# A change to a kernel

A Trainium2 kernel in raw Bass. Each change is traced through the code before it is run; then its result is given, and at the end why.

## The inputs

From the reference program:

~~~python
kernel_name = 'mk_early_fusion_d4_tok_img1024_r4_55c6be'
~~~

The reference program's inputs, by name, type and shape:

~~~text
x: float32 [32, 3, 96, 96]
txt: float32 [32, 32, 256]
L0_tok_W: float32 [256, 768]
L0_tok_b: float32 [256]
L0_attn_W_z: float32 [256, 256]
L0_attn_W_params: float32 [96, 256]
L0_attn_conv_w: float32 [256, 1, 4]
L0_attn_W_dt: float32 [256, 64]
L0_attn_b_dt: float32 [256]
L0_attn_A_log: float32 [256, 16]
L0_attn_D: float32 [256]
L0_attn_W_out: float32 [256, 256]
L0_ffn_Wg: float32 [256, 8]
L0_ffn_bg: float32 [8]
L0_ffn_W1: float32 [8, 256, 1024]
L0_ffn_W2: float32 [8, 1024, 256]
L0_ffn_W3: float32 [8, 256, 1024]
L1_attn_norm_w: float32 [256]
L1_attn_in_w: float32 [256, 512]
L1_attn_in_b: float32 [512]
L1_attn_conv_w: float32 [4, 256]
L1_attn_conv_b: float32 [256]
L1_attn_param_w: float32 [256, 768]
L1_attn_param_b: float32 [768]
L1_attn_skip: float32 [256]
L1_attn_out_w: float32 [256, 256]
L1_attn_out_b: float32 [256]
L1_ffn_fc1_A: float32 [64, 256, 64]
L1_ffn_fc1_B: float32 [64, 64, 1024]
L1_ffn_fc2_A: float32 [64, 1024, 64]
L1_ffn_fc2_B: float32 [64, 64, 256]
L1_ffn_fc1_logits: float32 [64]
L1_ffn_fc2_logits: float32 [64]
L2_attn_Wq: float32 [256, 256]
L2_attn_Wk: float32 [256, 256]
L2_attn_Wv: float32 [256, 256]
L2_attn_Wo: float32 [256, 256]
L2_ffn_Wg: float32 [256, 8]
L2_ffn_bg: float32 [8]
L2_ffn_We: float32 [8, 256, 256]
L2_ffn_be: float32 [8, 256]
L3_attn_Wq: float32 [256, 256]
L3_attn_Wk: float32 [64, 256]
L3_attn_Wv: float32 [64, 256]
L3_attn_Wo: float32 [256, 256]
L3_ffn_tile_sigs: float32 [8, 256]
L3_ffn_W: float32 [8, 256, 256]
L3_ffn_b: float32 [8, 256]
~~~

## The kernel

This version passes the check below. Parts that the changes do not touch are left out, as marked.

~~~python
from contextlib import ExitStack
import numpy as np
import concourse.bass as bass
from concourse import mybir
ALU = mybir.AluOpType
ACT = mybir.ActivationFunctionType
F32 = mybir.dt.float32
I32 = mybir.dt.int32
AX_X = mybir.AxisListType.X
P = 128
D = 256
HALVES = D // P
BATCH = 32
N_IMG = 36
N_TXT = 32
SEQ = N_IMG + N_TXT
TOKENS = BATCH * SEQ
TILES = TOKENS // P
CHUNK_BATCHES = [7, 7, 6, 6, 6]
CHUNKS = len(CHUNK_BATCHES)
CHUNK_B0 = [sum(CHUNK_BATCHES[:c]) for c in range(CHUNKS)]
NMAX = max(CHUNK_BATCHES) * SEQ
FAN_IN = 768
KT_TOK = FAN_IN // P
N_STATE = 16
DT_RANK = 64
CONV = 4
EXPERTS = 8
HIDDEN = 1024
HT = HIDDEN // P
# ... lines 31 to 35 left out
GROUP = 4
HEAD = 16
HPAD = 32
# ... lines 39 to 42 left out
class Banks:
# ... lines 44 to 46 left out
    def plan(self, key, freed_by):
        self.index[key] = len(self.freed)
        self.freed.append(freed_by)
    def at(self, key):
        return self.tensor[:, self.banks[self.index[key] % len(self.banks)], :]
    def wait_free(self, engine, key):
        i = self.index[key] - len(self.banks)
        if i >= 0:
            engine.wait_ge(*self.freed[i])
        return self.at(key)
def build(nc, t, out):
    with ExitStack() as ctx:
        def sb(name, shape, dt=F32):
            return ctx.enter_context(nc.sbuf_tensor(name, shape, dt))
        sems = {}
        def sem(name):
            if name not in sems:
                sems[name] = ctx.enter_context(nc.semaphore(name))
            return sems[name]
# ... lines 66 to 71 left out
        ones = sb("ones", [P, P])
        causal = sb("causal", [SEQ, SEQ])
        sq = sb("sq", [P, 2, HALVES, NMAX])
        std = sb("std", [P, 2, NMAX])
        rstd = sb("rstd", [P, 2, NMAX])
        wz = sb("wz", [P, HALVES, D])
        wpar = sb("wpar", [P, HALVES, DT_RANK + N_STATE])
        wdt = sb("wdt", [DT_RANK, D])
        wout0 = sb("wout0", [P, HALVES, D])
        conv0 = sb("conv0", [P, HALVES, CONV])
        dtb = sb("dtb", [P, HALVES])
        alog = sb("alog", [P, HALVES, N_STATE])
        a_neg = sb("a_neg", [P, HALVES, N_STATE])
# ... lines 85 to 90 stand in the diff
        w_attn = sb("w_attn", [P, 6 * HALVES * D])
        part = lambda a, n, **k: w_attn[:, a:a + n].rearrange("p (k n) -> p k n", **k)
        win1 = part(0, 4 * D, k=HALVES)
        wp1 = part(4 * D, 6 * D, k=HALVES)
        wout1 = part(10 * D, 2 * D, k=HALVES)
        vec1 = sb("vec1", [P, 2 + 4 + 8 + 2 + 6 + 2 + 2])
        wq2 = sb("wq2", [P, HALVES, D])
        wk2 = sb("wk2", [P, HALVES, D])
        wv2 = sb("wv2", [P, HALVES, D])
        wo2 = sb("wo2", [P, HALVES, D])
        wg0 = sb("wg0", [P, HALVES, EXPERTS])
        wg2 = sb("wg2", [P, HALVES, EXPERTS])
        sig3 = sb("sig3", [P, HALVES, EXPERTS])
# ... lines 104 to 125 left out
        w2c = w_late[:, HALVES * HIDDEN:].rearrange("p (k n) -> p k n", k=HT)
# ... lines 127 to 129 left out
        psum = ctx.enter_context(nc.psum_tensor("psum", [P, 8, 512], F32))
# ... lines 131 to 133 left out
            cursor[0] += n
            assert cursor[0] <= WORK - TOKENS, cursor
            return work[:, cursor[0] - n:cursor[0]]
        def full(parts=HALVES):
            return carve(parts * TOKENS).rearrange("p (m t) -> p m t", m=parts)
        cursor[0] = 0
        xp = carve(KT_TOK * BATCH * N_IMG).rearrange("p (k n) -> p k n", k=KT_TOK)
        wtok = carve(KT_TOK * D).rearrange("p (k n) -> p k n", k=KT_TOK)
        txt = carve(HALVES * BATCH * N_TXT).rearrange("p (m b t) -> p m b t", m=HALVES, t=N_TXT)
        cursor[0] = 0
        zs = full()
        u0 = full()
        dtx = full()
# ... lines 147 to 152 stand in the diff
        sp_a = sq[:, 0]
        sp_r = sq[:, 1]
        xcv0 = carve(HALVES * NMAX).rearrange("p (m n) -> p m n", m=HALVES)
        ytmp = xcv0
        cursor[0] = 0
        w13 = carve(2 * 2 * HALVES * HIDDEN).rearrange("p (r w k n) -> p r w k n", r=2, w=2, k=HALVES)
        w2 = carve(2 * HT * D).rearrange("p (r k n) -> p r k n", r=2, k=HT)
        xs = carve(2 * HALVES * NMAX).rearrange("p (r m n) -> p r m n", r=2, m=HALVES)
        hm = carve(2 * HT * NMAX).rearrange("p (r m n) -> p r m n", r=2, m=HT)
        sa = carve(2 * NMAX).rearrange("p (r n) -> p r n", r=2)
        cursor[0] = 0
        u1 = full()
        gs = full()
# ... lines 166 to 193 left out
        def chunk(c):
            return slice(CHUNK_B0[c] * SEQ, (CHUNK_B0[c] + CHUNK_BATCHES[c]) * SEQ)
        def ntok(c):
            return CHUNK_BATCHES[c] * SEQ
        def seqs(ap):
            return ap.rearrange("p (b t) -> p b t", t=SEQ)
# ... lines 200 to 205 left out
        A = Banks(psum, [0, 1, 2, 3, 4, 5])
        B = Banks(psum, [6, 7])
        pe_order = []
        def step(*what):
            pe_order.append(what)
        def plan_ln(b):
            for c in range(CHUNKS):
                A.plan(("mean", b, c), (sem("centred"), b * CHUNKS + c + 1))
                step("mean", b, c)
            for c in range(CHUNKS):
                if b == L1A:
                    A.plan(("var", b, c), (sem("rms_arg"), c + 1))
                else:
                    A.plan(("var", b, c), (sem("std_done"), b * CHUNKS + c + 1))
                step("var", b, c)
        def plan_h(key, block, c):
            for m in range(HALVES):
                A.plan((key, c, m), (h_ready, H(block + 1, c, m)))
            step(key, c)
        def plan_router(r):
            A.plan(("logits", r), (sem("logits_used"), r + 1))
            step("logits", r)
            for j in range(CHUNKS):
                A.plan(("gateT", r, j), (sem("gateT_kept"), r * CHUNKS + j + 1))
            step("gateT", r)
        def plan_gb(r, q):
            A.plan(("gb", r, q), (sem("x_gated"), 40 * r + q + 1))
            step("gb", r, q)
        for c in range(CHUNKS):
            for m in range(HALVES):
# ... lines 236 to 241 stand in the diff
        for c in range(CHUNKS):
            for m in range(HALVES):
                A.plan(("z", c, m), (sem("z_silu"), 2 * c + m + 1))
            A.plan(("par", c), (sem("par_kept"), c + 1))
            step("z", c)
        for c in range(CHUNKS):
            for m in range(HALVES):
                A.plan(("dt", c, m), (sem("dt_relu"), 2 * c + m + 1))
            step("dt", c)
        A.plan(("cb", 0), (sem("y_part"), 2))
        step("cb", 0)
        for k in range(CHUNKS * N_STATE):
            c, n = divmod(k, N_STATE)
            if n == 0:
                for m in range(HALVES):
                    B.plan(("yacc", c, m), (sem("y_gated"), 2 * c + m + 1))
            if k + 1 < CHUNKS * N_STATE:
                A.plan(("cb", k + 1), (sem("y_part"), 2 * (k + 1) + 2))
                step("cb", k + 1)
            step("yacc", k)
            if n == N_STATE - 1:
                for m in range(HALVES):
                    A.plan(("w2c", c, m), (sem("y_gated"), 2 * c + m + 1))
                step("w2c", c)
# ... lines 266 to 270 left out
        for q in range(NQ + 1):
            if q + 1 < NQ:
                plan_gb(0, q + 1)
            if q < NQ:
                for j in range(HT):
                    A.plan(("e1", q, j), (sem("e1_silu"), HT * q + j + 1))
                    A.plan(("e3", q, j), (sem("hidden"), HT * q + j + 1))
                step("e13", q)
            if q:
                e, c = divmod(q - 1, CHUNKS)
                for m in range(HALVES):
                    B.plan(("ey", q - 1, m), (h_ready, H(L1A, c, m)) if e == EXPERTS - 1
                           else (sem("h_expert"), 2 * (q - 1) + m + 1))
                step("ey", q - 1)
        plan_ln(L1A)
        for c in range(CHUNKS):
            for j in range(4):
                A.plan(("in1", c, j), (sem("in1_u"), 2 * c + j + 1) if j < 2 else (sem("in1_gate"), 2 * c + j - 1))
            step("in1", c)
        for c in range(CHUNKS):
            for j in range(6):
                A.plan(("par1", c, j), (sem("abc_done"), 6 * c + j + 1))
            step("par1", c)
# ... lines 294 to 296 left out
        for f in range(2):
            for j in range(4):
                A.plan(("comp", f, j), (sem("composed"), 4 * f + j + 1))
            step("comp", f)
        plan_ln(L1F)
        for c in range(CHUNKS + 1):
            if c < CHUNKS:
                for j in range(HT):
                    A.plan(("f1", c, j), (sem("f1_gelu"), HT * c + j + 1))
                step("f1", c)
            if c:
                for m in range(HALVES):
                    B.plan(("f2", c - 1, m), (h_ready, H(L2A, c - 1, m)))
                step("f2", c - 1)
        plan_ln(L2A)
        VP = [(CHUNK_BATCHES[c] + 1) // 2 for c in range(CHUNKS)]
        V0 = [sum(VP[:c]) for c in range(CHUNKS + 1)]
        for c in range(CHUNKS):
            for j in range(4):
                A.plan(("qk", c, j), (sem("qk_kept"), 4 * c + j + 1))
            for j in range(VP[c]):
                A.plan(("v2", c, j), (sem("v2_kept"), V0[c] + j + 1))
            step("qkv2", c)
            A.plan(("s2", c), (sem("s2_scaled"), c + 1))
            step("s2", c)
        for c in range(CHUNKS):
            A.plan(("pT2", c), (sem("pT2_kept"), c + 1))
            step("pT2", c)
            for m in range(HALVES):
                A.plan(("o2", c, m), (sem("o2_kept"), 2 * c + m + 1))
            step("o2", c)
# ... lines 328 to 330 left out
        def plan_dense(r, block):
            plan_gb(r, 0)
            for q in range(NQ):
                c, e = divmod(q, EXPERTS)
                if q + 1 < NQ:
                    plan_gb(r, q + 1)
                if e == 0:
                    for m in range(HALVES):
                        B.plan(("dy", r, c, m), (h_ready, H(block + 1, c, m)))
                step("dense", r, q)
        plan_dense(1, L2F)
        plan_ln(L3A)
        V3 = [(CHUNK_BATCHES[c] + 3) // 4 for c in range(CHUNKS)]
        V30 = [sum(V3[:c]) for c in range(CHUNKS + 1)]
        for c in range(CHUNKS):
            A.plan(("k3", c), (sem("k3_kept"), c + 1))
            for j in range(V3[c]):
                A.plan(("v3", c, j), (sem("v3_kept"), V30[c] + j + 1))
            step("kv3", c)
        def plan_s3(b):
            for j in range(GROUP):
                A.plan(("s3", b, j), (sem("s3_shifted"), GROUP * b + j + 1))
            step("s3", b)
        def plan_q3(c):
            for j in range(GROUP):
                A.plan(("q3", c, j), (sem("q3_kept"), GROUP * c + j + 1))
            step("q3", c)
        plan_q3(0)
        plan_s3(0)
        for b in range(BATCH):
            if b in CHUNK_B0 and CHUNK_B0.index(b) + 1 < CHUNKS:
                plan_q3(CHUNK_B0.index(b) + 1)
            if b + 1 < BATCH:
                plan_s3(b + 1)
            for g in range(KV_HEADS):
                A.plan(("pT3", b, g), (sem("pT3_kept"), KV_HEADS * b + g + 1))
            B.plan(("o3", b), (sem("o3_kept"), b + 1))
            step("pv3", b)
            if b + 1 == BATCH or b + 1 in CHUNK_B0:
                plan_h("out3", L3A, CHUNKS - 1 if b + 1 == BATCH else CHUNK_B0.index(b + 1) - 1)
# ... lines 371 to 373 left out
        chunk_of = [c for c in range(CHUNKS) for _ in range(CHUNK_BATCHES[c])]
# ... lines 375 to 377 left out
        def _(sp):
# ... lines 379 to 384 left out
            for dst, name in ((wz, "wz"), (wpar, "wpar"), (wdt, "wdt"), (wout0, "wout0"), (conv0, "conv0"),
                              (dtb, "dtb"), (alog, "alog"), (skip0, "skip0")):
                load(dst[:], name, "l0_loaded")
            load(a_t[DT_RANK:DT_RANK + N_STATE, 0, :], "alogT", "l0_loaded")
# ... lines 389 to 409 left out
            for i in range(2 * PRIM_TILES):
                f, kt = divmod(i, PRIM_TILES)
# ... lines 412 to 426 left out
        def _(pe):
            def product(dst, lhs, rhs, parts):
                for k in range(parts):
                    mm = pe.matmul(dst, lhs(k), rhs(k), start=(k == 0), stop=(k == parts - 1))
                return mm
            def mean(b, c):
# ... lines 433 to 436 left out
                dst = A.wait_free(pe, ("mean", b, c))
                product(dst[:, 0:ntok(c)], lambda k: mean_w[:], lambda k: h[:, k, chunk(c)],
                        HALVES).then_inc(sem("mean_done"), 1)
            def var(b, c):
                i = b * CHUNKS + c
                pe.wait_ge(sem("squared"), i + 1)
                dst = A.wait_free(pe, ("var", b, c))
                product(dst[:, 0:ntok(c)], lambda k: mean_w[:], lambda k: sq[:, i % 2, k, 0:ntok(c)],
                        HALVES).then_inc(sem("var_done"), 1)
            def into_h(key, w, rhs, c, parts=HALVES, ring=A, signal="to_h"):
# ... lines 447 to 449 left out
            def tok(c):
                if c == 0:
                    pe.wait_ge(sem("tok_loaded"), 48)
                nb, b0 = CHUNK_BATCHES[c], CHUNK_B0[c]
                for m in range(HALVES):
                    dst = A.wait_free(pe, ("tok", c, m))
                    product(dst[:, 0:nb * N_IMG], lambda k: wtok[:, k, m * P:(m + 1) * P],
                            lambda k: xp[:, k, b0 * N_IMG:(b0 + nb) * N_IMG], KT_TOK).then_inc(sem("tok_done"), 1)
            def prims():
                pe.wait_ge(sem("prim_exp"), 1)
                dst = A.wait_free(pe, ("prim_sum",))
                pe.matmul(dst[0:PRIMS, 0:2], ones[0:PRIMS, 0:PRIMS], pcol[:, :, 3], start=True,
                          stop=True).then_inc(sem("prim_sum"), 1)
# ... lines 463 to 468 stand in the diff
                pe.wait_ge(sem("normed"), c + 1)
                for m in range(HALVES):
                    dst = A.wait_free(pe, ("z", c, m))
                    product(dst[:, 0:ntok(c)], lambda k: wz[:, k, m * P:(m + 1) * P], lambda k: xn[:, k, chunk(c)],
                            HALVES).then_inc(sem("z_done"), 1)
                dst = A.wait_free(pe, ("par", c))
                product(dst[0:DT_RANK + N_STATE, 0:ntok(c)], lambda k: wpar[:, k, :], lambda k: xn[:, k, chunk(c)],
                        HALVES).then_inc(sem("par_done"), 1)
            def dt(c):
                pe.wait_ge(sem("par_kept"), c + 1)
                for m in range(HALVES):
                    dst = A.wait_free(pe, ("dt", c, m))
                    pe.matmul(dst[:, 0:ntok(c)], wdt[:, m * P:(m + 1) * P], pc[0:DT_RANK, chunk(c)], start=True,
                              stop=True).then_inc(sem("dt_done"), 1)
            def cb(k):
                c, n = divmod(k, N_STATE)
                lo, hi = DT_RANK, DT_RANK + N_STATE
                dst = A.wait_free(pe, ("cb", k))
                pe.matmul(dst[:, 0:ntok(c)], ident[lo:hi, lo + n:lo + n + 1].to_broadcast([N_STATE, P]),
                          pc[lo:hi, chunk(c)], start=True, stop=True).then_inc(sem("c_spread"), 1)
            def yacc(k):
                c, n = divmod(k, N_STATE)
                for m in range(HALVES):
                    g = 2 * k + m
                    dst = B.wait_free(pe, ("yacc", c, m)) if n == 0 else B.at(("yacc", c, m))
                    pe.wait_ge(sem("y_part"), g + 1)
                    pe.matmul(dst[:, 0:ntok(c)], ident[:], ym[:, g % 2, 0:ntok(c)], start=(n == 0),
                              stop=(n == N_STATE - 1)).then_inc(sem("y_added"), 1)
            def w2c_(c):
                if c == 0:
                    pe.wait_ge(sem("a_ready"), 1)
                lo, hi = DT_RANK, DT_RANK + N_STATE
                for m in range(HALVES):
                    dst = A.wait_free(pe, ("w2c", c, m))
# ... lines 503 to 507 left out
            def logits(r):
# ... lines 509 to 515 left out
                for i in range(TILES):
                    mm = product(dst[:, i * EXPERTS:(i + 1) * EXPERTS], lambda k: xn[:, k, i * P:(i + 1) * P],
                                 lambda k: w[:, k, :], HALVES)
                mm.then_inc(sem("logits_done"), 1)
# ... lines 520 to 526 left out
            def gb(r, q):
                e, c = divmod(q, CHUNKS) if r == 0 else divmod(q, EXPERTS)[::-1]
# ... lines 529 to 533 left out
            def e13(q):
                e, c = divmod(q, CHUNKS)
# ... lines 536 to 543 left out
            def ey(q):
                e, c = divmod(q, CHUNKS)
                pe.wait_ge(sem("hidden"), HT * (q + 1))
                for m in range(HALVES):
                    dst = B.wait_free(pe, ("ey", q, m))
# ... lines 549 to 567 left out
            def comp(f):
                banks = [A.wait_free(pe, ("comp", f, j)) for j in range(4)]
                for kt in range(PRIM_TILES):
# ... lines 571 to 574 left out
                    if f == 0:
                        for m in range(HALVES):
                            for n in range(2):
                                mm = pe.matmul(banks[2 * m + n], tile_short[:, s, m * P:(m + 1) * P],
                                               tile_long[:, s, n * 512:(n + 1) * 512], start=first_mm, stop=last_mm)
                    else:
                        for j in range(HT):
                            mm = pe.matmul(banks[j // 2][:, (j % 2) * D:(j % 2 + 1) * D],
                                           tile_long[:, s, j * P:(j + 1) * P], tile_short[:, s, :],
                                           start=first_mm and j % 2 == 0, stop=last_mm, skip_group_check=True)
                    mm.then_inc(sem("tile_used"), 1)
# ... lines 586 to 593 left out
            def f2(c):
                pe.wait_ge(sem("f1_gelu"), HT * (c + 1))
                into_h("f2", w2c, lambda k: hm1[:, c % 2, k, 0:ntok(c)], c, HT, B)
            def qkv2(c):
# ... lines 598 to 603 left out
                for j in range(VP[c]):
                    dst = A.wait_free(pe, ("v2", c, j))
                    for i in range(2 * j, min(2 * j + 2, CHUNK_BATCHES[c])):
                        b = CHUNK_B0[c] + i
                        mm = product(dst[0:SEQ, (i % 2) * D:(i % 2 + 1) * D], lambda k: xn[:, k, b * SEQ:(b + 1) * SEQ],
                                     lambda k: wv2[:, k, :], HALVES)
                    mm.then_inc(sem("v2_done"), 1)
            def s2(c):
                pe.wait_ge(sem("qk_kept"), 4 * c + 4)
                dst = A.wait_free(pe, ("s2", c))
                for i in range(CHUNK_BATCHES[c]):
                    b = CHUNK_B0[c] + i
                    mm = product(dst[0:SEQ, i * SEQ:(i + 1) * SEQ], lambda k: qk[:, k, b * SEQ:(b + 1) * SEQ],
                                 lambda k: qk[:, 2 + k, b * SEQ:(b + 1) * SEQ], HALVES)
                mm.then_inc(sem("s2_done"), 1)
            def pT2(c):
                pe.wait_ge(sem("p2_ready"), c + 1)
                dst = A.wait_free(pe, ("pT2", c))
                for i in range(CHUNK_BATCHES[c]):
# ... lines 623 to 625 left out
            def o2(c):
                pe.wait_ge(sem("pT2_kept"), c + 1)
                pe.wait_ge(sem("v2_kept"), V0[c + 1])
                for m in range(HALVES):
                    dst = A.wait_free(pe, ("o2", c, m))
                    for i in range(CHUNK_BATCHES[c]):
                        mm = pe.matmul(dst[:, i * SEQ:(i + 1) * SEQ], vb[0:SEQ, CHUNK_B0[c] + i, m * P:(m + 1) * P],
                                       pT[0:SEQ, c % 2, i * SEQ:(i + 1) * SEQ], start=True, stop=True)
                    mm.then_inc(sem("o2_done"), 1)
# ... lines 635 to 637 left out
            def dense(r, q):
                c, e = divmod(q, EXPERTS)
# ... lines 640 to 643 left out
                for m in range(HALVES):
                    dst = B.wait_free(pe, ("dy", r, c, m)) if e == 0 else B.at(("dy", r, c, m))
                    if e == 0:
                        pe.matmul(dst[:, 0:ntok(c)], bias[:, m * P:(m + 1) * P], gT[:, chunk(c)], start=True, stop=False)
                    for k in range(HALVES):
                        mm = pe.matmul(dst[:, 0:ntok(c)], w_last[:, e, k, m * P:(m + 1) * P],
                                       xs2[:, q % 2, k, 0:ntok(c)], start=False,
                                       stop=(e == EXPERTS - 1 and k == HALVES - 1))
                    if e == EXPERTS - 1:
                        mm.then_inc(sem("dense_out"), 1)
                    elif m == HALVES - 1:
                        mm.then_inc(sem("dense_used"), 1)
            def kv3(c):
# ... lines 657 to 662 left out
                for j in range(V3[c]):
                    dst = A.wait_free(pe, ("v3", c, j))
                    for i in range(4 * j, min(4 * j + 4, CHUNK_BATCHES[c])):
                        b = CHUNK_B0[c] + i
                        mm = product(dst[0:SEQ, (i % 4) * P:(i % 4 + 1) * P], lambda k: xn[:, k, b * SEQ:(b + 1) * SEQ],
                                     lambda k: wv3[:, k, :], HALVES)
                    mm.then_inc(sem("v3_done"), 1)
# ... lines 670 to 674 left out
            def s3(b):
                c = chunk_of[b]
                i = b - CHUNK_B0[c]
                pe.wait_ge(sem("q3_kept"), GROUP * (c + 1))
                pe.wait_ge(sem("k3_kept"), c + 1)
                for j in range(GROUP):
                    dst = A.wait_free(pe, ("s3", b, j))
                    pe.matmul(dst[0:SEQ, 0:KV_HEADS * SEQ], q3[:, c % 2, j, i * SEQ:(i + 1) * SEQ], kblk[:, b],
                              start=True, stop=True).then_inc(sem("s3_done"), 1)
            def pv3(b):
                c = chunk_of[b]
                pe.wait_ge(sem("p3_ready"), b + 1)
                for g in range(KV_HEADS):
                    dst = A.wait_free(pe, ("pT3", b, g))
                    for j in range(GROUP):
                        tr = pe.transpose(dst[0:SEQ, j * SEQ:(j + 1) * SEQ], p3[0:SEQ, b % 2, j, g, :],
                                          ident[0:SEQ, 0:SEQ])
                    tr.then_inc(sem("pT3_done"), 1)
                pe.wait_ge(sem("v3_kept"), V30[c + 1])
                dst = B.wait_free(pe, ("o3", b))
                for g in range(KV_HEADS):
                    pe.wait_ge(sem("pT3_kept"), KV_HEADS * b + g + 1)
                    mm = pe.matmul(dst[g * HPAD:(g + 1) * HPAD, 0:GROUP * SEQ], vb3[0:SEQ, b, g * HPAD:(g + 1) * HPAD],
                                   pT3[0:SEQ, g, :], start=True, stop=True, tile_position=(0, g * HPAD))
                mm.then_inc(sem("o3_done"), 1)
# ... lines 700 to 706 stand in the diff
                     "s3": s3, "pv3": pv3, "out3": out3}
            for name, *args in pe_order:
                steps[name](*args)
        @block.scalar
        def _(act):
            count = [0]
            def link(ins):
                count[0] += 1
                ins.then_inc(sem("act_chain"), 1)
                act.wait_ge(sem("act_chain"), count[0])
            def ln(b):
                for c in range(CHUNKS):
                    i = b * CHUNKS + c
# ... lines 720 to 722 left out
                    act.activation(sq[:, i % 2, :, 0:ntok(c)], xn[:, :, chunk(c)], ACT.Square).then_inc(sem("squared"), 1)
                for c in range(CHUNKS):
# ... lines 725 to 728 left out
                    act.activation(std[:, i % 2, 0:ntok(c)], A.at(("var", b, c))[:, 0:ntok(c)], ACT.Sqrt,
# ... lines 730 to 749 left out
            act.activation(a_t[DT_RANK:DT_RANK + N_STATE, 1, :], a_t[DT_RANK:DT_RANK + N_STATE, 0, :],
# ... lines 751 to 759 left out
            for c in range(CHUNKS):
# ... lines 761 to 764 left out
                copy(pc[0:DT_RANK + N_STATE, chunk(c)], A.at(("par", c))[0:DT_RANK + N_STATE, 0:ntok(c)], "par_kept")
                for m in range(HALVES):
                    act.wait_ge(sem("conv0"), 2 * c + m + 1)
                    act.activation(u0[:, m, chunk(c)], xcv0[:, m, 0:ntok(c)], ACT.Silu).then_inc(sem("u0_done"), 1)
            for c in range(CHUNKS):
                for m in range(HALVES):
# ... lines 771 to 773 left out
                    if g >= 2:
                        act.wait_ge(sem("dt_ready"), g - 1)
# ... lines 776 to 781 left out
            for k in range(CHUNKS * N_STATE):
                c, n = divmod(k, N_STATE)
                nb, b0 = CHUNK_BATCHES[c], CHUNK_B0[c]
                for m in range(HALVES):
                    g = 2 * k + m
                    if n == 0:
                        act.wait_ge(sem("dt_ready"), 2 * c + m + 1)
                    if g >= 2:
                        act.wait_ge(sem("scanned"), g - 1)
                    dst = a_buf[:, g % 2, 0:nb * (SEQ + 1)].rearrange("p (b t) -> p b t", t=SEQ + 1)[:, :, 1:SEQ + 1]
                    act.activation(dst, seqs(dtx[:, m, chunk(c)]), ACT.Exp, scale=a_neg[:, m, n:n + 1]).then_inc(
# ... lines 793 to 828 left out
            for f in range(2):
                act.wait_ge(sem("tile_used"), (f + 1) * PRIM_TILES)
                for j in range(4):
# ... lines 832 to 834 left out
                    else:
                        copy(w2c[:, 2 * j:2 * j + 2, :], src.rearrange("p (k n) -> p k n", k=2), "composed")
# ... lines 837 to 845 left out
            for c in range(CHUNKS):
# ... lines 847 to 849 left out
                for j in range(VP[c]):
                    n = min(2, CHUNK_BATCHES[c] - 2 * j)
                    b = CHUNK_B0[c] + 2 * j
# ... lines 853 to 872 left out
            for c in range(CHUNKS):
                act.wait_ge(sem("k3_done"), c + 1)
                src = A.at(("k3", c))
                for g in range(KV_HEADS):
                    rows = slice(g * HPAD, (g + 1) * HPAD)
                    ins = act.activation(kblk[rows, CHUNK_B0[c]:CHUNK_B0[c] + CHUNK_BATCHES[c], g, :],
                                         seqs(src[rows, 0:ntok(c)]), ACT.Copy)
                ins.then_inc(sem("k3_kept"), 1)
                for j in range(V3[c]):
                    n = min(4, CHUNK_BATCHES[c] - 4 * j)
                    b = CHUNK_B0[c] + 4 * j
# ... lines 884 to 886 left out
            def keep_q3(c):
                for j in range(GROUP):
                    act.wait_ge(sem("q3_done"), GROUP * c + j + 1)
                    if c >= 2 and j == 0:
                        act.wait_ge(sem("s3_done"), GROUP * CHUNK_B0[c - 1])
# ... lines 892 to 898 left out
            for b in range(BATCH):
                c = chunk_of[b]
                if b == CHUNK_B0[c] and c + 1 < CHUNKS:
# ... lines 902 to 910 left out
                i = b - CHUNK_B0[c]
                if i == 0 and c >= 1:
                    wait_h(act, L3F, c - 1)
                copy(oT3[:, :, i * SEQ:(i + 1) * SEQ],
                     B.at(("o3", b))[:, 0:GROUP * SEQ].rearrange("p (j t) -> p j t", j=GROUP), "o3_kept")
# ... lines 916 to 918 left out
        def _(dve):
            count = [0]
            def link(ins):
                count[0] += 1
                ins.then_inc(sem("dve_chain"), 1)
                dve.wait_ge(sem("dve_chain"), count[0])
            def ln(b):
                for c in range(CHUNKS):
                    i = b * CHUNKS + c
                    dve.wait_ge(sem("mean_done"), i + 1)
                    dve.tensor_tensor(xn[:, :, chunk(c)], h[:, :, chunk(c)],
                                      both(A.at(("mean", b, c))[:, 0:ntok(c)], ntok(c)), ALU.subtract).then_inc(
                        sem("centred"), 1)
                for c in range(CHUNKS):
# ... lines 933 to 940 left out
                    if b == L1A:
                        dve.wait_ge(sem("normed"), i + 1)
                        link(dve.tensor_tensor(r, r, r, ALU.mult))
                        dve.tensor_tensor(r, r, A.at(("var", b, c))[:, 0:n], ALU.mult).then_inc(sem("rms_arg"), 1)
# ... lines 945 to 949 left out
            to_h = [0]
            def add_h(block, key, c, ring=A, signal="to_h", bias=None):
                for m in range(HALVES):
                    to_h[0] += 1
                    dve.wait_ge(sem(signal), to_h[0])
                    dst, src = h[:, m, chunk(c)], ring.at((key, c, m))[:, 0:ntok(c)]
                    if bias is None:
                        ins = dve.tensor_tensor(dst, dst, src, ALU.add)
                    else:
                        ins = dve.scalar_tensor_tensor(dst, src, bias[:, m:m + 1], dst, ALU.add, ALU.add)
                    ins.then_inc(h_ready, 1)
            def conv(dst, src, taps, bias, signal):
                if bias is None:
                    link(dve.tensor_scalar(dst, src, taps[:, CONV - 1:CONV], None, ALU.mult))
                else:
                    link(dve.tensor_scalar(dst, src, taps[:, CONV - 1:CONV], bias, ALU.mult, ALU.add))
                d, s = seqs(dst), seqs(src)
                for k in range(1, CONV):
                    ins = dve.scalar_tensor_tensor(d[:, :, k:SEQ], s[:, :, 0:SEQ - k], taps[:, CONV - 1 - k:CONV - k],
                                                   d[:, :, k:SEQ], ALU.mult, ALU.add)
                    if k < CONV - 1:
                        link(ins)
                ins.then_inc(sem(signal), 1)
            def top1(src, dst, tmp, col):
                bc = lambda a: a.unsqueeze(2).to_broadcast([P, TILES, EXPERTS])
                link(dve.tensor_reduce(gcol[:, col], src, AX_X, ALU.max))
                link(dve.tensor_tensor(tmp, src, bc(gcol[:, col]), ALU.is_equal))
                link(dve.tensor_tensor(tmp, tmp, first[:].unsqueeze(1).to_broadcast([P, TILES, EXPERTS]), ALU.mult))
                link(dve.tensor_reduce(gcol[:, 7], tmp, AX_X, ALU.max))
                link(dve.tensor_tensor(dst, tmp, bc(gcol[:, 7]), ALU.is_equal))
            def router(r):
# ... lines 981 to 986 left out
                if r < 2:
                    bias = (bg0, bg2)[r][:].unsqueeze(1).to_broadcast([P, TILES, EXPERTS])
                    ins = dve.tensor_tensor(x, src, bias, ALU.add)
                else:
                    ins = dve.tensor_copy(x, src)
                ins.then_inc(sem("logits_used"), 1)
                dve.wait_ge(sem("logits_used"), r + 1)
                if r == 1:
                    link(dve.tensor_reduce(gcol[:, 2], x, AX_X, ALU.max))
                    dve.tensor_tensor(x, x, bc(gcol[:, 2]), ALU.subtract).then_inc(sem("router_shift"), 1)
                    dve.wait_ge(sem("router_exp"), 1)
                    link(dve.tensor_reduce(gcol[:, 2], x, AX_X, ALU.add))
# ... lines 999 to 1006 left out
                link(dve.tensor_tensor(rest, rest, x, ALU.add))
                top1(rest, oh2, tmp, 1)
                if r == 0:
                    dve.tensor_tensor(gcol[:, 2], gcol[:, 1], gcol[:, 0], ALU.subtract).then_inc(sem("top_shift"), 1)
                    dve.wait_ge(sem("top_exp"), 1)
                    link(dve.tensor_scalar(gcol[:, 4], gcol[:, 3], 1.0, None, ALU.add))
                    link(dve.reciprocal(gcol[:, 5], gcol[:, 4]))
                    link(dve.tensor_tensor(gcol[:, 6], gcol[:, 3], gcol[:, 5], ALU.mult))
                else:
                    link(dve.tensor_tensor(gcol[:, 2], gcol[:, 0], gcol[:, 1], ALU.add))
# ... lines 1017 to 1021 left out
                dve.tensor_tensor(res, oh1, oh2, ALU.add).then_inc(sem("gates"), 1)
            def gate_x(r, q, buf):
# ... lines 1024 to 1027 left out
                if r > 0 and q >= 2:
                    c2, e2 = divmod(q - 2, EXPERTS)
# ... lines 1030 to 1035 left out
            def dense(r, blk):
                gate_x(r, 0, xs2)
                for q in range(NQ):
                    if q + 1 < NQ:
                        gate_x(r, q + 1, xs2)
                    c, e = divmod(q, EXPERTS)
                    if e == EXPERTS - 1:
                        for m in range(HALVES):
                            dve.wait_ge(sem("dense_out"), HALVES * ((r - 1) * CHUNKS + c) + m + 1)
                            dve.tensor_tensor(h[:, m, chunk(c)], h[:, m, chunk(c)], B.at(("dy", r, c, m))[:, 0:ntok(c)],
                                              ALU.add).then_inc(h_ready, 1)
            dve.memset(mean_w[:], 1.0 / D)
            dve.memset(ones[:], 1.0)
            dve.memset(eps_ln[:], EPS_LN)
            dve.memset(eps_rms[:], EPS_RMS).then_inc(sem("dve_consts"), 1)
# ... lines 1051 to 1056 stand in the diff
            link(dve.tensor_tensor(w_f[:], w_f[:], a_keep[:], ALU.mult))
            link(dve.tensor_tensor(w_f[:], w_f[:], a_guard[:], ALU.add))
            link(dve.reciprocal(w_f[:], w_f[:]))
            at, gt, kt = a_t[rows, 1, :], a_t[rows, 2, :], a_t[rows, 3, :]
            link(dve.tensor_scalar(gt, at, 1e-5, None, ALU.is_lt))
            link(dve.tensor_scalar(at, at, -1.0, 1e-10, ALU.mult, ALU.add))
            link(dve.tensor_scalar(kt, gt, -1.0, 1.0, ALU.mult, ALU.add))
            link(dve.tensor_tensor(at, at, kt, ALU.mult))
            link(dve.tensor_tensor(at, at, gt, ALU.add))
            link(dve.reciprocal(at, at))
            dve.tensor_tensor(kt, at, kt, ALU.mult).then_inc(sem("a_ready"), 1)
            dve.wait_ge(sem("prim_loaded"), 7 * 16)
            for f in range(2):
# ... lines 1070 to 1073 left out
                link(dve.tensor_tensor(ptmp[:, f], ptmp[:, f], ptmp2[:, f], ALU.add))
                link(dve.tensor_reduce(pcol[:, f, 4:5], ptmp[:, f], AX_X, ALU.add))
                link(dve.tensor_scalar(pcol[:, f, 5:6], pcol[:, f, 4:5], float(TOP_PRIMS), None, ALU.is_lt))
                link(dve.tensor_reduce(pcol[:, f, 6:7], prow[:, f], AX_X, ALU.max))
                link(dve.tensor_tensor(pcol[:, f, 1:2], pcol[:, f, 0:1], pcol[:, f, 6:7], ALU.subtract))
            dve.tensor_copy(pcol[:, :, 7], pcol[:, :, 1]).then_inc(sem("prim_shift"), 1)
            dve.wait_ge(sem("prim_e"), 1)
            dve.tensor_tensor(pcol[:, :, 3], pcol[:, :, 2], pcol[:, :, 5], ALU.mult).then_inc(sem("prim_exp"), 1)
            for c in range(CHUNKS):
                nb, b0 = CHUNK_BATCHES[c], CHUNK_B0[c]
                for m in range(HALVES):
                    dve.wait_ge(sem("tok_done"), 2 * c + m + 1)
                    dve.tensor_scalar(seqs(h[:, m, chunk(c)])[:, :, 0:N_IMG],
                                      A.at(("tok", c, m))[:, 0:nb * N_IMG].rearrange("p (b t) -> p b t", t=N_IMG),
                                      tokb[:, m:m + 1], None, ALU.add).then_inc(h_ready, 1)
            ln(L0A)
            dve.wait_ge(sem("prim_sum"), 1)
            dve.reciprocal(pcol[:, :, 4], A.at(("prim_sum",))[0:PRIMS, 0:2]).then_inc(sem("prim_sum_used"), 1)
            dve.wait_ge(sem("prim_sum_used"), 1)
            link(dve.tensor_tensor(pcol[:, :, 7], pcol[:, :, 3], pcol[:, :, 4], ALU.mult))
            ptv = ptmp[:, 0, :].rearrange("p (f n) -> p f n", f=2)
            for f in range(2):
                ins = dve.tensor_scalar(ptv[:, f], pair[:], pcol[:, f, 7:8], None, ALU.mult)
            ins.then_inc(sem("prim_spread"), 1)
            for c in range(CHUNKS):
                for m in range(HALVES):
                    if c >= 1:
                        dve.wait_ge(sem("u0_done"), 2 * (c - 1) + m + 1)
                    conv(xcv0[:, m, 0:ntok(c)], xn[:, m, chunk(c)], conv0[:, m], None, "conv0")
            for c in range(CHUNKS):
                for m in range(HALVES):
                    g, n = 2 * c + m, ntok(c)
                    dve.wait_ge(sem("dt_ln"), g + 1)
                    r, l = seqs(sp_r[:, g % 2, 0:n]), seqs(sp_a[:, g % 2, 0:n])
# ... lines 1108 to 1152 stand in the diff
            def add_expert(q):
                e, c = divmod(q, CHUNKS)
                if e == 0:
                    dve.wait_ge(sem("h_plus_x"), c + 1)
                for m in range(HALVES):
                    dve.wait_ge(sem("expert_out"), 2 * q + m + 1)
                    if e:
                        dve.wait_ge(sem("h_expert"), 2 * (q - CHUNKS) + m + 1)
                    dve.tensor_tensor(h[:, m, chunk(c)], h[:, m, chunk(c)], B.at(("ey", q, m))[:, 0:ntok(c)],
                                      ALU.add).then_inc(h_ready if e == EXPERTS - 1 else sem("h_expert"), 1)
            for q in range(NQ + 1):
                if q + 1 < NQ:
                    gate_x(0, q + 1, xs)
# ... lines 1166 to 1185 left out
            for c in range(CHUNKS):
                N = ntok(c)
                for m in range(HALVES):
                    a, b, cc = (abc[:, c % 2, 2 * i + m, 0:N] for i in range(3))
# ... lines 1190 to 1193 left out
                    dve.memset(seqs(a)[:, :, 0:1], 0.0)
                    link(dve.tensor_tensor(b, b, u, ALU.mult))
                    link(dve.tensor_tensor_scan(a, a, b, 0.0, ALU.mult, ALU.add))
                    link(dve.tensor_tensor(cc, cc, a, ALU.mult))
                    link(dve.scalar_tensor_tensor(cc, u, sk1[:, m:m + 1], cc, ALU.mult, ALU.add))
# ... lines 1199 to 1205 left out
            for c in range(CHUNKS):
                add_h(L1F, "f2", c, B)
            ln(L2A)
            for c in range(CHUNKS):
                nb, N = CHUNK_BATCHES[c], ntok(c)
                s = seqs(pr[0:SEQ, c, 0:N])
# ... lines 1212 to 1214 left out
                dve.scalar_tensor_tensor(s, seqs(A.at(("s2", c))[0:SEQ, 0:N]), float(D) ** -0.5,
                                         causal[:].unsqueeze(1).to_broadcast([SEQ, nb, SEQ]), ALU.mult,
                                         ALU.add).then_inc(sem("s2_scaled"), 1)
                dve.wait_ge(sem("s2_scaled"), c + 1)
                link(dve.tensor_reduce(mx, s, AX_X, ALU.max))
                dve.tensor_tensor(s, s, bc(mx), ALU.subtract).then_inc(sem("s2_shifted"), 1)
            for c in range(CHUNKS):
                nb, N = CHUNK_BATCHES[c], ntok(c)
                s = seqs(pr[0:SEQ, c, 0:N])
# ... lines 1224 to 1226 left out
                link(dve.tensor_reduce(total, s, AX_X, ALU.add))
# ... lines 1228 to 1235 left out
            def shift3(b):
                if b >= 2:
                    dve.wait_ge(sem("pT3_done"), KV_HEADS * (b - 1))
                for j in range(GROUP):
                    dve.wait_ge(sem("s3_done"), GROUP * b + j + 1)
                    s = A.at(("s3", b, j))[0:SEQ, 0:KV_HEADS * SEQ].rearrange("p (g s) -> p g s", g=KV_HEADS)
                    mx = st3[0:SEQ, b % 2, 0, j * KV_HEADS:(j + 1) * KV_HEADS]
                    link(dve.tensor_reduce(mx, s, AX_X, ALU.max))
                    dve.tensor_tensor(p3[0:SEQ, b % 2, j], s, mx.unsqueeze(2).to_broadcast([SEQ, KV_HEADS, SEQ]),
                                      ALU.subtract).then_inc(sem("s3_shifted"), 1)
            shift3(0)
            for b in range(BATCH):
                if b in CHUNK_B0 and b:
                    add_h(L3A, "out3", CHUNK_B0.index(b) - 1)
# ... lines 1250 to 1254 left out
                link(dve.tensor_reduce(total, v, AX_X, ALU.add))
# ... lines 1256 to 1263 left out
        def _(pool):
# ... lines 1265 to 1276 left out
            for m in range(HALVES):
                ins = pool.tensor_copy(hv[:, m, :, N_IMG:SEQ], txt[:, m])
            ins.then_inc(sem("txt_placed"), 1)
            wait_h(pool, 0, CHUNKS - 1)
            pool.wait_ge(sem("txt_placed"), 1)
            for r in range(2):
                pool.memset(a_buf[:, r].rearrange("p (b t) -> p b t", t=SEQ + 1)[:, :, 0:1], 0.0)
            pool.memset(d1[:, :, :, 1:2], 0.0).then_inc(sem("edges"), 1)
            for c in range(CHUNKS):
                for m in range(HALVES):
                    d = d1[:, m, CHUNK_B0[c]:CHUNK_B0[c] + CHUNK_BATCHES[c], :]
                    u = seqs(u0[:, m, chunk(c)])
                    pool.wait_ge(sem("u0_done"), 2 * c + m + 1)
                    pool.tensor_copy(d[:, :, 0:1], u[:, :, 0:1])
                    pool.tensor_tensor(d[:, :, 2:SEQ + 1], u[:, :, 1:SEQ], u[:, :, 0:SEQ - 1], ALU.subtract).then_inc(
                        sem("steps_ready"), 1)
            def add_x(blk):
                for c in range(CHUNKS):
                    pool.wait_ge(sem("normed"), blk * CHUNKS + c + 1)
                    pool.tensor_tensor(h[:, :, chunk(c)], h[:, :, chunk(c)], xn[:, :, chunk(c)], ALU.add).then_inc(
# ... lines 1297 to 1299 left out
            for i in range(2 * PRIM_TILES):
                f, kt = divmod(i, PRIM_TILES)
# ... lines 1302 to 1321 left out
def layouts(i):
    patch = i["x"].reshape(BATCH, 3, 6, 16, 6, 16).transpose(1, 3, 5, 0, 2, 4).reshape(FAN_IN, BATCH * N_IMG)
    wpar = i["L0_attn_W_params"]
    wpar = np.concatenate([wpar[:DT_RANK], wpar[DT_RANK + N_STATE:]], 0).T
# ... lines 1326 to 1338 left out
    return {
# ... lines 1340 to 1344 left out
        "skip0": halves(i["L0_attn_D"]),
# ... lines 1346 to 1381 left out
~~~

## The check

Each version is built for the chip and then run in the instruction-level simulator with its race detector on. The run must end, and the outputs must be finite and agree with the reference within bounds. A version can fail by a data race, a semaphore race, a deadlock, NaN or inf, wrong values, a read of memory that it has not written, or a refusal by the build. The simulator fills memory that was never written with NaN and refuses most reads of bytes that still belong to an earlier tile.

## Change 1, to the kernel above

~~~diff
--- before.py
+++ after.py
@@ -85,6 +85,8 @@
         a_keep = sb("a_keep", [P, HALVES, N_STATE])
         a_guard = sb("a_guard", [P, HALVES, N_STATE])
         w_f = sb("w_f", [P, HALVES, N_STATE])
+        guarded = sb("guarded", [P, 1])
+        any_guard = sb("any_guard", [1, 1], I32)
         a_t = sb("a_t", [P, 4, D])
         skip0 = sb("skip0", [P, HALVES])
         tokb = sb("tokb", [P, HALVES])
@@ -147,6 +149,7 @@
         d1 = carve(HALVES * BATCH * (SEQ + 1)).rearrange("p (m b t) -> p m b t", m=HALVES, t=SEQ + 1)
         pc = carve(TOKENS)
         NS = max(CHUNK_BATCHES) * (SEQ + 1)
+        d_sel = sq[:].rearrange("p r m n -> p (r m n)")[:, 0:2 * NS].rearrange("p (r n) -> p r n", r=2)
         a_buf = carve(2 * NS).rearrange("p (r n) -> p r n", r=2)
         f_buf = carve(2 * NS).rearrange("p (r n) -> p r n", r=2)
         ym = carve(2 * NMAX).rearrange("p (r n) -> p r n", r=2)
@@ -236,6 +239,8 @@
                 A.plan(("tok", c, m), (h_ready, H(0, c, m)))
             step("tok", c)
         plan_ln(L0A)
+        A.plan(("guards",), (sem("guards_kept"), 1))
+        step("guards")
         A.plan(("prim_sum",), (sem("prim_sum_used"), 1))
         A.plan(("prim_w",), (sem("prim_w_kept"), 1))
         step("prims")
@@ -463,6 +468,11 @@
                 pe.wait_ge(sem("prim_spread"), 1)
                 dst = A.wait_free(pe, ("prim_w",))
                 pe.matmul(dst[:, 0:2 * PRIM_TILES], sel2[:], ptmp[:, 0, :], start=True, stop=True).then_inc(sem("prim_w"), 1)
+            def guards():
+                pe.wait_ge(sem("guards_listed"), 1)
+                dst = A.wait_free(pe, ("guards",))
+                pe.matmul(dst[0:1, 0:1], ones[:, 0:1], guarded[:], start=True, stop=True).then_inc(
+                    sem("guards_counted"), 1)
             def z(c):
                 if c == 0:
                     pe.wait_ge(sem("l0_loaded"), 9 * 16)
@@ -700,7 +710,7 @@
             def out3(c):
                 pe.wait_ge(sem("o3_kept"), CHUNK_B0[c] + CHUNK_BATCHES[c])
                 into_h("out3", wo3, lambda k: oT3[:, k, 0:ntok(c)], c, GROUP)
-            steps = {"mean": mean, "var": var, "tok": tok, "prims": prims, "z": z, "dt": dt, "cb": cb, "yacc": yacc,
+            steps = {"mean": mean, "var": var, "tok": tok, "prims": prims, "guards": guards, "z": z, "dt": dt, "cb": cb, "yacc": yacc,
                      "w2c": w2c_, "out0": out0, "logits": logits, "gateT": gateT, "gb": gb, "e13": e13, "ey": ey,
                      "in1": in1, "par1": par1, "out1": out1, "comp": comp, "f1": f1, "f2": f2, "qkv2": qkv2,
                      "s2": s2, "pT2": pT2, "o2": o2, "out2": out2, "dense": dense, "kv3": kv3, "q3": q3_,
@@ -1051,6 +1061,8 @@
             dve.wait_ge(sem("a_exp"), 1)
             rows = slice(DT_RANK, DT_RANK + N_STATE)
             link(dve.tensor_scalar(a_guard[:], a_neg[:], 1e-5, None, ALU.is_lt))
+            dve.tensor_reduce(guarded[:], a_guard[:].rearrange("p m n -> p (m n)"), AX_X, ALU.max).then_inc(
+                sem("guards_listed"), 1)
             link(dve.tensor_scalar(a_keep[:], a_guard[:], -1.0, 1.0, ALU.mult, ALU.add))
             link(dve.tensor_scalar(a_neg[:], a_neg[:], -1.0, None, ALU.mult))
             link(dve.tensor_scalar(w_f[:], a_neg[:], 1e-10, None, ALU.add))
@@ -1108,45 +1120,80 @@
                     d = seqs(dtx[:, m, chunk(c)])
                     dve.tensor_tensor(d[:, :, 1:SEQ], r[:, :, 0:SEQ - 1], l[:, :, 0:SEQ - 1], ALU.add)
                     dve.tensor_tensor(d[:, :, 0:1], r[:, :, 0:1], l[:, :, 0:1], ALU.add).then_inc(sem("dt_ready"), 1)
-            def scan(g):
+            def scan(g, general):
                 k, m = divmod(g, 2)
-                c = k // N_STATE
-                n = CHUNK_BATCHES[c] * (SEQ + 1)
-                b0 = CHUNK_B0[c]
+                c, n = divmod(k, N_STATE)
+                seq = slice(CHUNK_B0[c], CHUNK_B0[c] + CHUNK_BATCHES[c])
+                N = CHUNK_BATCHES[c] * (SEQ + 1)
+                added = d1[:, m, seq, :].rearrange("p b t -> p (b t)")
+                dve.wait_ge(sem("steps_ready"), 2 * c + m + 1)
+                if general:
+                    sel = d_sel[:, g % 2, 0:N]
+                    s3 = sel.rearrange("p (b t) -> p b t", t=SEQ + 1)
+                    d, u = seqs(dtx[:, m, chunk(c)]), seqs(u0[:, m, chunk(c)])
+                    guard, keep = a_guard[:, m, n:n + 1], a_keep[:, m, n:n + 1]
+                    if g >= 2:
+                        dve.wait_ge(sem("scanned"), g - 1)
+                    general_link(dve.memset(sel, 0.0))
+                    general_link(dve.scalar_tensor_tensor(s3[:, :, 1:2], d[:, :, 0:1], guard, u[:, :, 0:1],
+                                                          ALU.mult, ALU.mult))
+                    general_link(dve.scalar_tensor_tensor(s3[:, :, 2:SEQ + 1], d[:, :, 1:SEQ], guard,
+                                                          u[:, :, 0:SEQ - 1], ALU.mult, ALU.mult))
+                    general_link(dve.scalar_tensor_tensor(sel, added, keep, sel, ALU.mult, ALU.add))
+                    added = sel
                 dve.wait_ge(sem("decay"), g + 1)
-                dve.wait_ge(sem("steps_ready"), 2 * c + m + 1)
                 if g >= 2:
                     dve.wait_ge(sem("y_part"), g - 1)
-                dve.tensor_tensor_scan(f_buf[:, g % 2, 0:n], a_buf[:, g % 2, 0:n],
-                                       d1[:, m, b0:b0 + CHUNK_BATCHES[c], :].rearrange("p b t -> p (b t)"), 0.0,
+                dve.tensor_tensor_scan(f_buf[:, g % 2, 0:N], a_buf[:, g % 2, 0:N], added, 0.0,
                                        ALU.mult, ALU.add).then_inc(sem("scanned"), 1)
             NG = 2 * CHUNKS * N_STATE
-            scan(0)
-            for g in range(NG):
-                k, m = divmod(g, 2)
-                c, n = divmod(k, N_STATE)
-                if g + 1 < NG:
-                    scan(g + 1)
-                dve.wait_ge(sem("scanned"), g + 1)
-                dve.wait_ge(sem("c_spread"), k + 1)
-                if g >= 2:
-                    dve.wait_ge(sem("y_added"), g - 1)
-                f = f_buf[:, g % 2, 0:CHUNK_BATCHES[c] * (SEQ + 1)].rearrange("p (b t) -> p b t", t=SEQ + 1)
-                dve.scalar_tensor_tensor(seqs(ym[:, g % 2, 0:ntok(c)]), f[:, :, 1:SEQ + 1], w_f[:, m, n:n + 1],
-                                         seqs(A.at(("cb", k))[:, 0:ntok(c)]), ALU.mult, ALU.mult).then_inc(
-                    sem("y_part"), 1)
-                if n == N_STATE - 1 and m == 1:
+            def scans(general):
+                scan(0, general)
+                for g in range(NG):
+                    k, m = divmod(g, 2)
+                    c, n = divmod(k, N_STATE)
+                    if g + 1 < NG:
+                        scan(g + 1, general)
+                    dve.wait_ge(sem("scanned"), g + 1)
+                    dve.wait_ge(sem("c_spread"), k + 1)
+                    if g >= 2:
+                        dve.wait_ge(sem("y_added"), g - 1)
+                    f = f_buf[:, g % 2, 0:CHUNK_BATCHES[c] * (SEQ + 1)].rearrange("p (b t) -> p b t", t=SEQ + 1)
+                    dve.scalar_tensor_tensor(seqs(ym[:, g % 2, 0:ntok(c)]), f[:, :, 1:SEQ + 1], w_f[:, m, n:n + 1],
+                                             seqs(A.at(("cb", k))[:, 0:ntok(c)]), ALU.mult, ALU.mult).then_inc(
+                        sem("y_part"), 1)
+                    if n < N_STATE - 1 or m == 0:
+                        continue
                     for mm in range(HALVES):
                         N = ntok(c)
                         dve.wait_ge(sem("cw_done"), 2 * c + mm + 1)
                         dve.wait_ge(sem("y_added"), 2 * (c * N_STATE + N_STATE - 1) + mm + 1)
                         y = ytmp[:, mm, 0:N]
-                        link(dve.scalar_tensor_tensor(y, A.at(("w2c", c, mm))[:, 0:N], skip0[:, mm:mm + 1],
-                                                      u0[:, mm, chunk(c)], ALU.subtract, ALU.mult))
-                        link(dve.tensor_tensor(y, B.at(("yacc", c, mm))[:, 0:N], y, ALU.subtract))
+                        scan_link(dve.scalar_tensor_tensor(y, A.at(("w2c", c, mm))[:, 0:N], skip0[:, mm:mm + 1],
+                                                           u0[:, mm, chunk(c)], ALU.subtract, ALU.mult))
+                        scan_link(dve.tensor_tensor(y, B.at(("yacc", c, mm))[:, 0:N], y, ALU.subtract))
                         dve.tensor_tensor(zs[:, mm, chunk(c)], y, zs[:, mm, chunk(c)], ALU.mult).then_inc(
                             sem("y_gated"), 1)
                     add_h(L0A, "out0", c)
+            steps_seen = [0, 0]
+            def general_link(ins):
+                steps_seen[0] += 1
+                ins.then_inc(sem("general_chain"), 1)
+                dve.wait_ge(sem("general_chain"), steps_seen[0])
+            def scan_link(ins):
+                steps_seen[1] += 1
+                ins.then_inc(sem("scan_chain"), 1)
+                dve.wait_ge(sem("scan_chain"), steps_seen[1])
+            dve.wait_ge(sem("guards_counted"), 1)
+            dve.tensor_copy(any_guard[:], A.at(("guards",))[0:1, 0:1]).then_inc(sem("guards_kept"), 1)
+            dve.wait_ge(sem("guards_kept"), 1)
+            flag = dve.value_load(any_guard[0:1, 0:1], min_val=0, max_val=P)
+            before = to_h[0]
+            with dve.If(flag > 0):
+                scans(True)
+            to_h[0], steps_seen[1] = before, 0
+            with dve.Else():
+                scans(False)
             ln(L0F)
             router(0)
             gate_x(0, 0, xs)
~~~

### Trace

1. The hunks in order.
- SBUF: `guarded` [P, 1] fp32 and `any_guard` [1, 1] int32, a few bytes per partition.
- `d_sel`: a view of the first 2*NS elements of `sq`.
- Plan: `A.plan(("guards",), (sem("guards_kept"), 1))` and `step("guards")`, between `plan_ln(L0A)` and the prims.
- PE: new `guards()`, a 1x1 matmul after `guards_listed`, incrementing `guards_counted`.
- `steps`: one new entry.
- DVE, constants part: `tensor_reduce` of `a_guard` into `guarded`, incrementing `guards_listed`.
- DVE, scan part: `scan` gains a general form, the loop moves into `scans(general)`, chains `general_chain` and `scan_chain` replace `link`, and a copy from PSUM, `value_load`, `If` and `Else` are added.

2. `guarded`. `link(dve.tensor_scalar(a_guard[:], ...))` waits for `a_guard` before the reduce reads it. The reduce runs over 32 elements and writes all 128 partitions. PE waits `guards_listed` >= 1 before reading. `ones` is memset by DVE earlier, before `dve_consts`, and the reduce comes later on the same engine with chain waits between. The matmul has K=128, M=1, N=1: ones[:,0:1].T @ guarded, a count from 0 to 128. Operands are in SBUF and the output in PSUM, legal for TensorE. This closes.

3. `d_sel` bounds. NMAX = 7*68 = 476, so `sq` holds 2*2*476 = 1904 elements per partition. NS = 7*69 = 483, and 2*NS = 966 fits. It overlays `sp_a` and 14 elements of `sp_r`. The writers of these on ACT belong to the dt steps, and DVE has passed `dt_ln` >= 10 before any scan. The next use of `sq` is `ln(L0F)` on ACT, after `h_ready` from the scans' `add_h`. No conflict in the printed lines.

4. Python counters across the branches. `before = to_h[0]` and `to_h[0], steps_seen[1] = before, 0` make both branches trace with the same `to_h` and `scan_chain` values. `general_chain` exists only in the If branch. `link` is not used inside either branch: `scan`, `scans` and `add_h` do not call it, so `dve_chain` stays in step. The increments of `scanned`, `y_part`, `y_gated` and `h_ready` are equal in both branches. This closes.

5. `any_guard`. `tensor_copy` from `A.at(("guards",))[0:1, 0:1]` to int32 is a VectorE read of PSUM after `guards_counted`, and `guards_kept` is waited on before `value_load`. The value lies within 0 to P. The data path closes; its position on the DVE queue needs its own step.

6. Ring A index of the new entry. Banks [0..5], six slots. Planned first: tok, 5 chunks * 2 = 10 entries, indices 0 to 9. `plan_ln(L0A)`: mean 10 to 14, var 15 to 19. Then guards = 20 (bank 2), prim_sum = 21, prim_w = 22, z(0,0) = 23, z(0,1) = 24, par(0) = 25, z(1,0) = 26 (bank 2 again). `wait_free` for index 26 takes i = 20, so PE executes `wait_ge(guards_kept, 1)` before the first product of z(1,0). The hunk's line numbers (236 to 241 originally) show that no other plan lies between.

7. Question: can DVE raise `guards_kept` before PE gets past z(1,0)? Its only increment is `dve.tensor_copy(any_guard[:], ...).then_inc(sem("guards_kept"), 1)`. In program order it stands after `ln(L0A)`, the prim part, the conv loop over all chunks, and the `dt_ready` loop over all ten g. The `def`s before it emit nothing; they only place the call there.

8. The DVE queue by hand. After `ln(L0A)` and the prims, conv c = 0 has no u0 wait. Conv c = 1 waits `u0_done` >= 1, then 2. ACT produces those from chunk 0: its loop handles z(0,*) (`z_silu`), then the par(0) copy, then Silu of `xcv0` after `conv0` 1 and 2. PE gives z(0,0), z(0,1) and par(0) without needing index 20, so this trip runs. Conv c = 2, m = 0 waits `u0_done` >= 3. That comes from ACT's chunk 1 trip, after its copy `copy(pc[...], A.at(("par", c)) ..., "par_kept")` for c = 1, which needs par(1) from PE. PE issues par(1) after z(1,0), and z(1,0) waits for `guards_kept`. DVE therefore stops at conv c = 2.

9. A cross-check that does not use the partly omitted ACT loop: the `dt_ready` loop waits `dt_ln` >= 1 at g = 0. `dt_ln` stands for the ACT result of the dt product, whose PE step `dt` is planned after all five z steps. PE is inside z(1), so dt(0) is never issued. Even without conv, DVE could not reach the copy.

10. Can another path free the bank? `wait_ge(*self.freed[i])` on PE names only `guards_kept`, and only the one `tensor_copy` increments it. PE runs `pe_order` in sequence, so no later step goes around the wait. Prims do not help: their sums at 21 and 22 are released by DVE before conv and ask only for indices 15 and 16, released by `std_done` of the norm. The guards matmul itself takes index 20, needing index 14 (`centred` 5), which DVE gives in `ln(L0A)`. So the matmul finishes, `guards_counted` becomes 1, and only the consumer stands too late.

11. Remaining places. The new scan order moves `decay` after the general work and `steps_ready` before it; Pool and ACT do not depend on that order. The `If` on one engine holds waits and increments equal on both sides. Semaphore growth is six (`guards_listed`, `guards_counted`, `guards_kept`, `general_chain`, `scan_chain`, none per loop trip), with the sixth not found on recount: five. The Trainium skill's "Trainium Architecture — The Big Picture" gives 256 per core; the total cannot be formed from the printed lines.

12. Weighing. The cycle is PE at z(1,0) waiting `guards_kept` -> DVE, stopped in the conv loop waiting `u0_done` 3 -> ACT waiting for chunk 1's PE products -> PE. It depends on no timing and no input value, and comes before the branch and the general path are reached. No race or bad value was found ahead of it. The forecast is a deadlock in the L0 input projection of chunk 1.

Verdict before the run: it deadlocks (chance of passing: 3 in 100).

### Result

The version deadlocked.

~~~text
DeadlockException: Deadlock detected!
simulate(): machine quiescent with 65 timeline(s) still parked — deadlock:
  core 0 I-10531: parked on SemWait { wait: SyncWait { sync_type: semaphore, id: 207, ant_name: Some("u0_done"), wait_mode: sem_ge_imm, wait_value: Some(3), wait_reg: None }, receive_overhead_ns: 7 }
  core 0 I-17906: parked on SemWait { wait: SyncWait { sync_type: semaphore, id: 207, ant_name: Some("u0_done"), wait_mode: sem_ge_imm, wait_value: Some(3), wait_reg: None }, receive_overhead_ns: 35 }
[cut]
~~~

## Trying a fix

Steps 6 to 8 found it: both printed parks, on `u0_done` >= 3, fit DVE's conv c = 2, m = 0 and Pool's c = 1, m = 0; the other parks are cut. `guards_kept` must rise before conv, so the PSUM copy moves directly behind `ln(L0A)`.

~~~diff
--- before.py
+++ after.py
@@ -1100,4 +1100,6 @@
                                       tokb[:, m:m + 1], None, ALU.add).then_inc(h_ready, 1)
             ln(L0A)
+            dve.wait_ge(sem("guards_counted"), 1)
+            dve.tensor_copy(any_guard[:], A.at(("guards",))[0:1, 0:1]).then_inc(sem("guards_kept"), 1)
             dve.wait_ge(sem("prim_sum"), 1)
             dve.reciprocal(pcol[:, :, 4], A.at(("prim_sum",))[0:PRIMS, 0:2]).then_inc(sem("prim_sum_used"), 1)
@@ -1185,6 +1187,4 @@
                 ins.then_inc(sem("scan_chain"), 1)
                 dve.wait_ge(sem("scan_chain"), steps_seen[1])
-            dve.wait_ge(sem("guards_counted"), 1)
-            dve.tensor_copy(any_guard[:], A.at(("guards",))[0:1, 0:1]).then_inc(sem("guards_kept"), 1)
             dve.wait_ge(sem("guards_kept"), 1)
             flag = dve.value_load(any_guard[0:1, 0:1], min_val=0, max_val=P)
~~~

PE issues `guards` after the five `var` products, whose inputs do not need the copy, so DVE's earlier wait ends and bank 2 is free before z(1,0). `any_guard` has its own SBUF and still holds the count at `value_load`. No semaphore or space is added. The branch now runs for the first time; its register load, jump and separate chains could hide a second fault, but their counts agree, so passing is likely. Chance of passing: 82 in 100.

The patched version passed the check.

The run confirms that the check passes with the copy behind `ln(L0A)`; it does not show which branch ran, and no chip ran it. The patch cures the fault and keeps the change. "`guards_kept` must rise before conv" is too strong: before conv c = 2, m = 0 is enough. Given up is the copy's place after the `dt_ready` loop; the general form should wait for `dt_ready` >= 10 before `d_sel` and `dtx`.

## Why change 1 failed

The deciding rule comes from the code, in `wait_free`: the release of a ring bank may not stand behind work that needs that bank again. Before the change z(1,0) had index 25 and reused index 19, the last `var` bank, which `std_done` frees inside the norm, so no conv result was needed. A chip would hang too, since these are real semaphore waits that nothing can satisfy.

The trace in hindsight. The forecast of a deadlock was right, and steps 6 to 8 decided it.

Step 11 is false where it says "holds waits and increments equal on both sides". The general branch adds `general_chain` increments and waits and further `scanned` waits; only the counts of the shared semaphores match, as step 4 says.

Step 10 says the prim sums are "released by DVE before conv". `prim_sum_used` is, but the line raising `prim_w_kept` is left out, so that half was unseen. Step 8 also leaned on partly omitted ACT lines, and so did step 9: the line that raises `dt_ln` is left out too.

Step 3 names `dt_ln` >= 10, which orders ACT's writes before the scans. It does not order DVE's own reads of `sp_a` and `sp_r` at g = 8 and 9; in the failing version the late copy and the wait for `guards_kept` behind it stood between those reads and the general form, and in the patched version the copy does not.

To carry over. When an entry is added to a ring of PSUM banks, compute which later product takes the same bank, and check that the releasing instruction does not stand on its engine's queue behind waits that need that product or anything PE issues after it.
